# A change to a kernel

A Trainium2 kernel in raw Bass. Each change is traced through the code before it is run; then its result is given, and at the end why.

## The reference

~~~python
import numpy as np
import jax
import jax.numpy as jnp
def _softmax(x, axis=-1):
    return jax.nn.softmax(x, axis=axis)
def _gelu(x):
    return jax.nn.gelu(x, approximate=True)
def _silu(x):
    return jax.nn.silu(x)
def _sigmoid(x):
    return jax.nn.sigmoid(x)
def _layernorm(x, axis=-1, eps=1e-05):
    m = jnp.mean(x, axis=axis, keepdims=True)
    v = jnp.var(x, axis=axis, keepdims=True)
    return (x - m) / jnp.sqrt(v + eps)
def _scatter_add(tgt, idx, src, axis=0):
    return tgt.at[idx].add(src)
def _segment_sum(src, seg, n):
    return jax.ops.segment_sum(src, seg, n)
kernel_name = 'mk_adj_preln_d1_adj_r2_eeea70'
def setup_inputs(seed: int=0):
    np.random.seed(seed)
    _w = jnp.asarray
    def _rec_inputs():
        import jax
        import jax.numpy as jnp
        _gk = jax.random.key(seed)
        x = -0.0005207 + 1.001 * jax.random.normal(jax.random.fold_in(_gk, 1), (4096, 128), jnp.float32)
        _a = jax.random.bernoulli(jax.random.fold_in(_gk, 2), 0.00195312, (4096, 4096))
        adj = _a.astype(jnp.int32)
        return (x, adj)
    x, adj = _rec_inputs()
    def _L0_gnn_setup():
        import jax, jax.numpy as jnp
        import numpy as np
        ALPHA = 0.2
        MASK_VAL = -9000000000000000.0
        key = jax.random.key(seed)
        k1, k2, k3, k4 = jax.random.split(key, 4)
        N, Fin, Fout = (4096, 128, 128)
        h = jax.random.normal(k1, (N, Fin), dtype=jnp.float32)
        adj = jax.random.randint(k2, (N, N), 0, 2, dtype=jnp.int32)
        W = jax.random.normal(k3, (Fin, Fout), dtype=jnp.float32) * 0.06
        a = jax.random.normal(k4, (2 * Fout, 1), dtype=jnp.float32) * 0.06
        return {'h': h, 'adj': adj, 'W': W, 'a': a}
    _L0_gnn_all = _L0_gnn_setup()
    _L0_gnn_in = {k: v for k, v in _L0_gnn_all.items() if k in ('W', 'a')}
    del _L0_gnn_all
    return {'x': x, 'adj': adj, 'L0_gnn_W': _L0_gnn_in['W'], 'L0_gnn_a': _L0_gnn_in['a']}
def reference(x, adj, L0_gnn_W, L0_gnn_a):
    import jax
    import jax.numpy as jnp
    def _L0_gnn_ref(h, adj, W, a):
        import jax, jax.numpy as jnp
        import numpy as np
        ALPHA = 0.2
        MASK_VAL = -9000000000000000.0
        Fout = W.shape[1]
        Wh = h @ W
        a1, a2 = (a[:Fout, 0], a[Fout:, 0])
        e = (Wh @ a1)[:, None] + (Wh @ a2)[None, :]
        e = jnp.where(e > 0, e, ALPHA * e)
        e = jnp.where(adj > 0, e, MASK_VAL)
        attention = jax.nn.softmax(e, axis=1)
        h_prime = attention @ Wh
        return jax.nn.elu(h_prime)
    h = jnp.maximum(_layernorm(x, axis=-1), 0.0)
    x = x + _L0_gnn_ref(h, adj, L0_gnn_W, L0_gnn_a)
    return x
_drawn_inputs = setup_inputs
def setup_inputs(seed=0):
    import zlib
    import numpy as np
    out = dict(_drawn_inputs(seed))
    spreads = {}
    factors = {}
    for name, (base, spread) in spreads.items():
        noise = np.random.default_rng([zlib.crc32(name.encode()), seed]).standard_normal(out[name].shape)
        drawn = base * np.exp(spread * noise) if base else spread * noise
        out[name] = jnp.asarray(drawn.astype(out[name].dtype))
    for name, factor in factors.items():
        out[name] = (out[name] * factor).astype(out[name].dtype)
    return out
~~~

## The kernel

This version passes the check below. Parts that the changes do not touch are left out, as marked.

~~~python
from contextlib import ExitStack
import math
import concourse.bass as bass
from concourse import mybir
ALU = mybir.AluOpType
ACT = mybir.ActivationFunctionType
AX = mybir.AxisListType
F32 = mybir.dt.float32
F16 = mybir.dt.float16
BF16 = mybir.dt.bfloat16
I32 = mybir.dt.int32
U32 = mybir.dt.uint32
U8 = mybir.dt.uint8
P = 128
BT = 4
BLOCK = BT * P
CT = 2 * BT
CHUNK = CT * P
EPS = 1e-5
ALPHA = 0.2
B = 1.0 - ALPHA
LOG_WEIGHT = 7.5 * math.log(2.0)
LOG_VALUE = 10.0 * math.log(2.0)
SEED = 2.0 ** -50
WEIGHT_RANGE = (0.6, 60000.0)
VALUE_SQUARES = 60000.0 ** 2
VALUE_RMS = 4.0
MASKED = 9e15
RING = 4
QUARTER = 32
WORDS = 4
PT = 3
def bass_graph_attention(nc: bass.Bass, x: bass.AP, adj: bass.AP, w: bass.AP, a: bass.AP, out: bass.AP):
    N, F = x.shape
    T = N // P
    NB = N // BLOCK
    G = NB // 2
    C = N // CHUNK
    U = NB
    NA = U + U // 2
    LOADS = [*range(U)] + [n for i in range(4) for n in (U + i, NA + i)] + [*range(NA + 4, C * U)]
    AT = [LOADS.index(n) for n in range(C * U)]
    FILLED = [len([m for m in LOADS[:AT[n] + 1] if AT[m] % RING == AT[n] % RING and (m < NA) == (n < NA)]) for n in range(C * U)]
    V = F + 1
    W2 = F + 2
    VP = 160
    LO, HI = 0, 1
    BANKS = ((0, 3), (3, 6), (6, 8))
# ... lines 49 to 53 left out
    x_lin = x.rearrange("(c p t) f -> c p (t f)", p=P, t=CT)
    out_lin = out.rearrange("(c p t) f -> c p (t f)", p=P, t=CT)
    adj_set = adj.rearrange("(c h r t) (s k j) -> c s h k r t j", h=4, r=QUARTER, t=CT, k=4, j=BLOCK)
    adj_rows_v = adj.rearrange("(b p q) j -> b p q j", p=P, q=BT)
    out_rows_v = out.rearrange("(b p q) f -> b p q f", p=P, q=BT)
    with ExitStack() as ctx:
        def sb(name, shape, dt):
            return ctx.enter_context(nc.sbuf_tensor(name, shape, dt))
        def ps(name, shape, dt):
            return ctx.enter_context(nc.psum_tensor(name, shape, dt))
        def sem(name):
            return ctx.enter_context(nc.semaphore(name))
# ... lines 66 to 74 left out
        val = sb("val", [P, T, 2, VP], F16)
        val_flat = val[:].rearrange("p t e v -> p (t e v)")
        val_word = val_flat.bitcast(F32).rearrange("p (t e v) -> p t e v", t=T, e=2)
        wh_sb = sb("wh_sb", [P, T, W2], F32)
        second = sb("second", [P, 4 * CHUNK], F32)
        h_t = second[:, 0:2 * CHUNK].rearrange("p (b i) -> p b i", b=4)
        v32 = second[:, 2 * CHUNK:4 * CHUNK].rearrange("p (g t f) -> p g t f", g=2, t=CT)
        num = sb("num", [P, CT, V], F32)
        hp = sb("hp", [P, CT, F], F32)
        neg = sb("neg", [P, CT, F], F32)
        pos = v32[:, 0]
        w_sb = sb("w_sb", [P, W2], F32)
        wa_t = sb("wa_t", [P, W2], F32)
        a_sb = sb("a_sb", [2, F], F32)
        ident = sb("ident", [P, P], F32)
        ident_b = sb("ident_b", [P, P], BF16)
        log_weight = sb("log_weight", [P, 1], F32)
        log_value = sb("log_value", [P, 1], F32)
        step_bias = sb("step_bias", [P, 1], F32)
        warm = sb("warm", [P, 1], F32)
        stats = sb("stats", [P, T, 6], F32)
        twice = sb("twice", [P, T], F32)
        apart = sb("apart", [P, T], F32)
        spread_sq = sb("spread_sq", [P, T], F32)
        var4 = sb("var4", [P, T], F32)
        half_rstd = sb("half_rstd", [P, T], F32)
        minus_half = sb("minus_half", [P, CT], F32)
        gq = sb("gq", [P, 2, T], F32)
        gq_hi = sb("gq_hi", [P, 2, T], F32)
        gq_word = sb("gq_word", [P, 2, T], F32)
        dv = sb("dv", [P, T], F32)
        seed_row = sb("seed_row", [P, V], F32)
        rz = sb("rz", [P, CT], F32)
        ones = sb("ones", [P, 1], F32)
        squares = sb("squares", [P, G], F32)
        in_range = sb("in_range", [P, 2 * T + G], F32)
        above_low = sb("above_low", [P, 2 * T], F32)
        check = sb("check", [P, 2], F32)
        outside = sb("outside", [1, 2], F32)
        general = sb("general", [1, 1], I32)
        slot = [raw[:, s].rearrange("p t j -> p (t j)") for s in range(RING)]
        adj_rows = slot[1]
        score = slot[2].bitcast(F32)
        keep = slot[3].bitcast(F32)
        weights_t = keep.rearrange("p (t i) -> p t i", i=P)
        f2_row = g_row[:]
        row_max = sb("row_max", [P, 2], F32)
        row_sum = sb("row_sum", [P, 2], F32)
        x_tile, res_tile, hp_tile, pos_tile, neg_tile = hn[:, 0, 0], hn[:, 0, 1], hn[:, 0, 2], hn[:, 0, 3], hn[:, 1, 0]
        acc = ps("acc", [P, 4, 512], F32)
        mask_t = ps("mask_t", [P, 2, 2, 512], F32)
        aux = acc[:, 3, :]
        words_h = words[:].bitcast(F16).rearrange("p s (i e) -> p s i e", e=2)
        gq_word_h = gq_word[:].bitcast(F16).rearrange("p u (t e) -> p u t e", e=2)
        mask_pairs = mask[:].bitcast(BF16).rearrange("p s t (j h) -> p s t j h", h=2)
        maskt_pairs = mask_t[:].bitcast(BF16)
        maskt_quads = mask_t[:].rearrange("p s h x -> p s (h x)").bitcast(U32)
        maskt_fourths = mask_t[:].rearrange("p s h x -> p s (h x)").bitcast(U8).rearrange("p s (i e) -> p s e i", e=4)
        set_bytes = [second[:].bitcast(U8).rearrange("p (h t j) -> p h t j", h=RING, t=CT), mask]
        set_quads = [second[:].bitcast(U32), mask[:].rearrange("p h t j -> p (h t j)").bitcast(U32)]
        maskt_bytes = mask_t[:].bitcast(U8).rearrange("p s h (i e) -> p s h i e", e=2)
        def acc_tile(t):
            return acc[:, t // PT, (t % PT) * V:(t % PT + 1) * V]
        def acc_bank(k):
            t0, t1 = BANKS[k]
            return acc[:, k, 0:(t1 - t0) * V].rearrange("p (t v) -> p t v", v=V)
        def projected(bank, n):
            return bank[:, 0:n * W2].rearrange("p (t f) -> p t f", f=W2)
        def group(g):
            return slice(g * CT, (g + 1) * CT)
        def turned_bank(b):
            return mask_t[:, 1, b % 2, :]
        def rows_of(c):
            t0 = T * VP // 2 + c % 2 * CHUNK
            return val_flat.bitcast(F32)[:, t0:t0 + CHUNK].rearrange("p (t f) -> p t f", f=F)
        x_in = [sem(f"x_in{b}") for b in range(NB)]
        w_in = sem("w_in")
        raw_in = [[sem(f"raw_in{s}_{k}") for k in range(2)] for s in range(RING)]
        set_in = [sem(f"set_in{h}") for h in range(RING)]
        set_turned = sem("set_turned")
        pad_clear = sem("pad_clear")
        pad_ready = sem("pad_ready")
        val_moved = [sem(f"val_moved{k}") for k in range(2)]
        rows_in = [sem(f"rows_in{c}") for c in range(C)]
        first_bytes = sem("first_bytes")
        act_bytes = sem("act_bytes")
        turned = sem("turned")
        words_ready = sem("words_ready")
        words_free = sem("words_free")
        acc_done = sem("acc_done")
        acc_free = sem("acc_free")
        ident_ready = sem("ident_ready")
        consts = sem("consts")
        warm_ready = sem("warm_ready")
        dve_chain = sem("dve_chain")
        mean_in = sem("mean_in")
        var_ready = sem("var_ready")
        rstd_ready = sem("rstd_ready")
        hn_dve = sem("hn_dve")
        hn_act = sem("hn_act")
        hn_pool = sem("hn_pool")
        wt_ps = sem("wt_ps")
        wt_ready = sem("wt_ready")
        wa_ps = sem("wa_ps")
        wa_ready = sem("wa_ready")
        ht_ps = sem("ht_ps")
        ht_ready = sem("ht_ready")
        wh_ps = sem("wh_ps")
        wh_ready = sem("wh_ready")
        exps_ready = sem("exps_ready")
        word_ready = sem("word_ready")
        v32_first = sem("v32_first")
        v32_ready = sem("v32_ready")
        vh_ready = sem("vh_ready")
        vl_first = sem("vl_first")
        vl_ready = sem("vl_ready")
        z_ready = sem("z_ready")
        spread_ps = sem("spread_ps")
        grow_ready = sem("grow_ready")
        wh_sum = sem("wh_sum")
        mean_ps = sem("mean_ps")
        mean_ready = sem("mean_ready")
        rz_ready = sem("rz_ready")
        hp_ready = sem("hp_ready")
        neg_ready = sem("neg_ready")
        pos_ready = sem("pos_ready")
        ex_ready = sem("ex_ready")
        sum_ready = sem("sum_ready")
        res_ready = sem("res_ready")
        less_one = sem("less_one")
        last_rz = sem("last_rz")
        last_pos = sem("last_pos")
        last_ex = sem("last_ex")
        last_res = sem("last_res")
        out_done = sem("out_done")
        squares_ready = sem("squares_ready")
        check_ready = sem("check_ready")
        check_ps = sem("check_ps")
        act_done = sem("act_done")
        pool_done = sem("pool_done")
        general_ready = sem("general_ready")
        gen_spread = sem("gen_spread")
        gen_row = sem("gen_row")
        gen_in = sem("gen_in")
        gen_step = sem("gen_step")
        gen_max = sem("gen_max")
        gen_exp = sem("gen_exp")
        gen_turned = sem("gen_turned")
        gen_copied = sem("gen_copied")
        gen_prod = sem("gen_prod")
        gen_neg = sem("gen_neg")
        gen_elu = sem("gen_elu")
        gen_res = sem("gen_res")
        gen_out = sem("gen_out")
        GEN_STEPS = 10
        OUT_DMAS = C - 1 + 3
        SP_QUARTERS, ACT_QUARTERS = (0, 1), (2, 3)
        block = ctx.enter_context(nc.Block())
        def wait_bank(engine, c, k):
            if k < 2:
                engine.wait_ge(acc_done, 2 * c + k + 1)
            else:
                engine.wait_ge(words_free, U * BT * (c + 1))
        @block.sync
        def _(sp):
            def load_x(b):
                sp.dma_start(x_sb[:, b * BT:(b + 1) * BT, :], x_v[b]).then_inc(x_in[b], 16)
            def load_raw(n, k):
                rows = adj_v[0, k, n] if n < U else adj_lin[n // U, n % U][:, k * BT:(k + 1) * BT]
                i = AT[n] % RING
                sp.dma_start(raw[:, i, k * BT:(k + 1) * BT], rows).then_inc(raw_in[i][k], 16)
            def load_set(n):
                i = AT[n] % RING
                for k in SP_QUARTERS:
                    sp.dma_start(raw[k * QUARTER:(k + 1) * QUARTER, i], adj_set[n // U, n % U // 4, n % 4, k]).then_inc(set_in[i], 16)
            def move_values(b):
                k = b // 4
                sp.dma_start(val_set[b % 4 * QUARTER:(b % 4 + 1) * QUARTER, 16 * k:16 * k + 16].rearrange("p (l q) e v -> p l (q e v)", l=4),
                             val[:, b * BT:(b + 1) * BT].rearrange("p q e v -> p (q e v)")).then_inc(val_moved[k], 16)
            def load_rows(c):
                if c == 0:
                    sp.dma_start(rows_of(c).rearrange("p (b q) f -> p b (q f)", b=2), x_v[0:2].rearrange("b p q f -> p b (q f)")).then_inc(rows_in[c], 16)
                else:
                    sp.dma_start(rows_of(c).rearrange("p t f -> p (t f)"), x_lin[c]).then_inc(rows_in[c], 16)
            for b in range(4):
                load_x(b)
            load_raw(0, 0)
            for b in range(4, 6):
                load_x(b)
            load_raw(0, 1)
            for b in range(6, NB):
                load_x(b)
            for at in range(1, C * U):
                n = LOADS[at]
                if n >= NA:
                    sp.wait_ge(act_bytes, 2 * (at - RING) + 1)
                    load_set(n)
                else:
                    for k in range(2):
                        if (at, k) == (RING, 0):
                            sp.wait_ge(first_bytes, 1)
                        elif at >= RING:
                            sp.wait_ge(act_bytes, 2 * (at - RING) + (k if LOADS[at - RING] < NA else 1))
                        load_raw(n, k)
                if at == U + 1:
                    sp.wait_ge(vl_first, 2)
                    sp.wait_ge(vl_ready, G - 1)
                    sp.wait_ge(pad_ready, 2)
                    sp.wait_ge(ht_ps, NB)
                    for b in range(4, NB):
                        move_values(b)
                if at == U + 3:
                    for b in range(4):
                        move_values(b)
                if at == U + 4:
                    sp.wait_ge(words_free, 6 * BT)
                    sp.wait_ge(val_moved[1], 4 * 16)
                    load_rows(0)
                if at == 2 * U:
                    sp.wait_ge(words_free, U * BT)
                    load_rows(1)
                if at == 22:
                    sp.wait_ge(out_done, 16)
                    load_rows(2)
            sp.wait_ge(out_done, 2 * 16)
            load_rows(C - 1)
            last = out_lin[C - 1].rearrange("p (t f) -> p t f", f=F)
            for k, (t0, t1) in enumerate(BANKS):
                sp.wait_ge(last_res, k + 1)
                sp.dma_start(last[:, t0:t1], rows_of(C - 1)[:, t0:t1]).then_inc(out_done, 16)
            sp.wait_ge(general_ready, 1)
            with sp.If(sp.value_load(general[0:1, 0:1], min_val=0, max_val=1) > 0):
                sp.wait_ge(out_done, 16 * OUT_DMAS)
                with sp.Fori(0, NB) as b:
                    with sp.Fori(0, BT) as q:
                        sp.wait_ge(gen_res, b * BT + q + 1)
                        sp.nop(nofuse=True)
                        sp.dma_start(adj_rows, adj_rows_v[bass.ds(b, 1), :, bass.ds(q, 1)].rearrange("g p q j -> (g p q) j")
                                     ).then_inc(gen_in, 16)
                        sp.dma_start(x_tile, x_v[bass.ds(b, 1), :, bass.ds(q, 1)].rearrange("g p q f -> (g p q) f")
                                     ).then_inc(gen_in, 16)
                        sp.wait_ge(gen_res, b * BT + q + 2)
                        sp.nop(nofuse=True)
                        sp.dma_start(out_rows_v[bass.ds(b, 1), :, bass.ds(q, 1)].rearrange("g p q f -> (g p q) f"), res_tile
                                     ).then_inc(gen_out, 16)
                        sp.wait_ge(gen_out, (b * BT + q + 1) * 16)
                        sp.nop(nofuse=True)
            sp.wait_ge(out_done, 16 * OUT_DMAS)
        @block.gpsimd
        def _(pool):
            nc.gpsimd.memset(ident[:], 0.0).then_inc(ident_ready, 1)
            pool.wait_ge(ident_ready, 1)
            nc.gpsimd.affine_select(out=ident[:], in_=ident[:], compare_op=ALU.not_equal, fill=1.0, base=0,
                                    pattern=[[-1, P]], channel_multiplier=1).then_inc(ident_ready, 1)
            pool.wait_ge(ident_ready, 2)
            nc.gpsimd.tensor_copy(ident_b[:], ident[:]).then_inc(ident_ready, 1)
            nc.gpsimd.memset(ones[:], 1.0)
            nc.gpsimd.memset(seed_row[:], SEED).then_inc(consts, 1)
            nc.gpsimd.memset(val_word[:, :, :, V // 2:VP // 2], 0.0).then_inc(pad_clear, 1)
            pool.sem_inc(hp_ready, 1)
            def inverse_deviation(i, t0, t1):
                pool.wait_ge(var_ready, i + 1)
                nc.gpsimd.tensor_tensor(half_rstd[:, t0:t1], var4[:, t0:t1], minus_half[:, 0:t1 - t0], ALU.pow).then_inc(rstd_ready, 1)
            def centre(b):
                pool.wait_ge(mean_in, b // 2 + 2)
                pool.wait_ge(ht_ps, b - 1)
                for q in range(2, BT):
                    t = b * BT + q
                    last = nc.gpsimd.tensor_scalar(hn[:, b % 2, q], x_sb[:, t], -2.0, twice[:, t:t + 1], ALU.mult, ALU.add)
                last.then_inc(hn_pool, 1)
            def weigh(g):
                pool.wait_ge(z_ready, 2)
                if g == 2:
                    pool.wait_ge(vl_first, 2)
                if g == 3:
                    pool.wait_ge(vl_ready, 1)
                nc.gpsimd.tensor_tensor(v32[:, g % 2], wh_sb[:, group(g), 0:F],
                                        dv[:, group(g)].unsqueeze(2).broadcast_to([P, CT, F]), ALU.mult).then_inc(v32_ready, 1)
                pool.wait_ge(vh_ready, g + 2)
                nc.gpsimd.tensor_tensor(val[:, group(g), 1, 0:F], v32[:, g % 2], val[:, group(g), 0, 0:F], ALU.subtract
                                        ).then_inc(vl_ready, 1)
            inverse_deviation(0, 0, BT)
            inverse_deviation(1, BT, CT)
            for g in range(1, G):
                centre(2 * g)
                centre(2 * g + 1)
                inverse_deviation(g + 1, g * CT, (g + 1) * CT)
            for g in range(1, G):
                weigh(g)
            total = hp
            nc.gpsimd.tensor_tensor(total[:], wh_sb[:, group(0), 0:F], wh_sb[:, group(1), 0:F], ALU.add).then_inc(wh_sum, 1)
            for g in range(2, G):
                pool.wait_ge(wh_sum, g - 1)
                nc.gpsimd.tensor_tensor(total[:], total[:], wh_sb[:, group(g), 0:F], ALU.add).then_inc(wh_sum, 1)
            for i, n in enumerate((4, 2, 1)):
                pool.wait_ge(wh_sum, G - 1 + i)
                nc.gpsimd.tensor_tensor(total[:, 0:n], total[:, 0:n], total[:, n:2 * n], ALU.add).then_inc(wh_sum, 1)
            def tail(c):
                pool.wait_ge(rz_ready, c + 1)
                nc.gpsimd.tensor_tensor(hp[:], num[:, :, 0:F], rz[:].unsqueeze(2).broadcast_to([P, CT, F]), ALU.mult
                                        ).then_inc(hp_ready, 1)
                pool.wait_ge(hp_ready, c + 2)
                pool.nop(nofuse=True)
                nc.gpsimd.tensor_scalar(neg[:], hp[:], 0.0, None, ALU.min).then_inc(neg_ready, 1)
                pool.wait_ge(pos_ready, c + 1)
                pool.wait_ge(rows_in[c], 16)
                nc.gpsimd.tensor_tensor(hp[:], hp[:], rows_of(c), ALU.add).then_inc(sum_ready, 1)
                pool.wait_ge(res_ready, c + 1)
            pool.wait_ge(squares_ready, G)
            pool.wait_ge(mean_ps, 1)
            for c in range(C - 1):
                tail(c)
            pool.wait_ge(rows_in[C - 1], 16)
            nc.gpsimd.tensor_scalar(hp[:], rows_of(C - 1), -1.0, None, ALU.add).then_inc(less_one, 1)
            pool.drain().then_inc(pool_done, 1)
        @block.scalar
        def _(act):
            act.dma_start(w_sb[:, 0:F], w).then_inc(w_in, 16)
            act.dma_start(a_sb[:], a.rearrange("(k o) e -> k (o e)", k=2)).then_inc(w_in, 16)
            act.wait_ge(consts, 6)
            nc.scalar.activation(warm[:], warm[:], ACT.Exp).then_inc(warm_ready, 1)
            def centre(b):
                act.wait_ge(mean_in, b + 1 if b < 2 else b // 2 + 2)
                if b >= 2:
                    act.wait_ge(ht_ps, b - 1)
                for q in range(2) if b >= 2 else range(2, BT):
                    t = b * BT + q
                    last = nc.scalar.activation(hn[:, b % 2, q], x_sb[:, t], ACT.Identity, scale=-2.0, bias=twice[:, t:t + 1])
                last.then_inc(hn_act, 1)
            def rectify(b):
                act.wait_ge(ht_ps, b + 1)
                if b >= 4:
                    act.wait_ge(wh_ps, 3 * (b // 2 - 2) + 3)
                nc.scalar.activation(h_t[:, b % 4], turned_bank(b), ACT.Relu, scale=-1.0).then_inc(ht_ready, 1)
            def exponentials(g0, g1):
                act.wait_ge(wh_ready, 3 * g1)
                tt = slice(g0 * CT, g1 * CT)
                f1, f2 = (wh_sb[:, tt, F + u] for u in range(2))
                for row, f, scale, bias in ((gq[:, 0, tt], f1, -B, log_weight), (gq[:, 1, tt], f2, B, log_weight),
                                            (dv[:, tt], f2, ALPHA, log_value)):
                    nc.scalar.activation(row, f, ACT.Exp, scale=scale, bias=bias[:, 0:1]).then_inc(exps_ready, 1)
            def high_values(g, t0, t1):
                if g == 0:
                    act.wait_ge(v32_first, t1 // BT)
                else:
                    act.wait_ge(v32_ready, g)
                nc.scalar.copy(val[:, g * CT + t0:g * CT + t1, 0, 0:F], v32[:, g % 2, t0:t1]).then_inc(vh_ready, 1)
            def to_bytes(c, u, k):
                n = c * U + u
                i = AT[n] % RING
                act.wait_ge(raw_in[i][k], FILLED[n] * 16)
                if n >= RING:
                    act.wait_ge(turned, n - RING + 1)
                nc.scalar.activation(mask[:, u % RING, k * BT:(k + 1) * BT], raw[:, i, k * BT:(k + 1) * BT], ACT.Sign,
                                     scale=1.0, bias=step_bias[:, 0:1]).then_inc(act_bytes, 1)
            def set_to_bytes(n):
                i, h, slot_in = (n - NA) // 4, n % 4, AT[n] % RING
                act.wait_ge(set_in[slot_in], 64 * FILLED[n])
                if i == 0:
                    act.wait_ge(vl_ready, G - 1)
                    act.wait_ge(wh_ps, 3 * G)
                elif i == 1:
                    act.wait_ge(turned, U + h + 1)
                else:
                    act.wait_ge(set_turned, 4 * (i - 1))
                for k in range(2):
                    nc.scalar.activation(set_bytes[i % 2][:, h, k * BT:(k + 1) * BT], raw[:, slot_in, k * BT:(k + 1) * BT], ACT.Sign,
                                         scale=1.0, bias=step_bias[:, 0:1]).then_inc(act_bytes, 1)
            def load_set(at):
                if at >= C * U or LOADS[at] < NA:
                    return
                n, i = LOADS[at], at % RING
                act.wait_ge(act_bytes, 2 * (at - RING) + 1)
                for k in ACT_QUARTERS:
                    act.dma_start(raw[k * QUARTER:(k + 1) * QUARTER, i], adj_set[n // U, n % U // 4, n % 4, k]).then_inc(set_in[i], 16)
            def row_copy(g, k):
                act.wait_ge(spread_ps, 2 * g + k + 1)
                if g == 0:
                    nc.scalar.copy(g_row[:, k * 512:(k + 1) * 512], mask_t[:, 0, k, :]).then_inc(grow_ready, 1)
                else:
                    nc.scalar.copy(g_row[:, g * CHUNK:(g + 1) * CHUNK].rearrange("p (l q k h) -> p k l q h", l=2, q=BT, k=2)[:, k],
                                   aux.rearrange("p (q h l) -> p l q h", q=BT, l=2)).then_inc(grow_ready, 1)
            def square(g):
                if g >= 1:
                    act.wait_ge(squares_ready, g)
                nc.scalar.activation(neg[:], val[:, group(g), 0, 0:F], ACT.Square, accum_out=squares[:, g:g + 1]
                                     ).then_inc(squares_ready, 1)
            centre(0)
            centre(1)
            act.wait_ge(wt_ps, 1)
            nc.scalar.copy(wa_t[:], aux[:, 0:W2]).then_inc(wt_ready, 1)
            rectify(0)
            act.wait_ge(wa_ps, 1)
            nc.scalar.copy(w_sb[:, F:W2], aux[:, F:W2]).then_inc(wa_ready, 1)
            rectify(1)
            centre(2)
            centre(3)
            exponentials(0, 1)
            rectify(2)
            rectify(3)
            row_copy(0, 0)
            row_copy(0, 1)
            high_values(0, 0, BT)
            to_bytes(0, 0, 1)
            centre(4)
            centre(5)
            rectify(4)
            rectify(5)
            high_values(0, BT, CT)
            centre(6)
            centre(7)
            to_bytes(0, 1, 0)
            rectify(6)
            rectify(7)
            to_bytes(0, 1, 1)
            exponentials(1, G)
            to_bytes(0, 2, 0)
            to_bytes(0, 2, 1)
            high_values(1, 0, CT)
            to_bytes(0, 3, 0)
            high_values(2, 0, CT)
            to_bytes(0, 3, 1)
            high_values(3, 0, CT)
            for i in range(2 * (G - 1)):
                row_copy(1 + i // 2, i % 2)
                to_bytes(0, 4 + i // 2, i % 2)
            load_set(U + 1)
            to_bytes(0, 7, 0)
            to_bytes(0, 7, 1)
            act.wait_ge(vh_ready, 2 + G - 1)
            for g in range(G):
                square(g)
            def tail(c):
                act.wait_ge(neg_ready, c + 1)
                nc.scalar.activation(hp[:], hp[:], ACT.Relu).then_inc(pos_ready, 1)
                nc.scalar.activation(neg[:], neg[:], ACT.Exp).then_inc(ex_ready, 1)
            def store(c):
                act.wait_ge(res_ready, c + 1)
                if c == 0:
                    act.dma_start(out_v[c].rearrange("p b q f -> p b (q f)"),
                                  rows_of(c).rearrange("p (b q) f -> p b (q f)", b=2)).then_inc(out_done, 16)
                else:
                    act.dma_start(out_lin[c], rows_of(c).rearrange("p t f -> p (t f)")).then_inc(out_done, 16)
            for at in range(U, C * U):
                n = LOADS[at]
                if n < NA:
                    for k in range(2):
                        to_bytes(1, n % U, k)
                else:
                    set_to_bytes(n)
                load_set(at - 1 + RING)
                if at == 14:
                    tail(0)
                if at == 16:
                    store(0)
                if at == 23:
                    tail(1)
                if at == 27:
                    store(1)
            tail(2)
            store(2)
            nc.scalar.activation(warm[:], warm[:], ACT.Exp).then_inc(warm_ready, 1)
            act.drain().then_inc(act_done, 1)
            for k, (t0, t1) in enumerate(BANKS):
                act.wait_ge(last_rz, k + 1)
                if k < 2:
                    for t in range(t0, t1):
                        last = nc.scalar.activation(pos[:, t], num[:, t, 0:F], ACT.Relu, scale=rz[:, t:t + 1])
                    last.then_inc(last_pos, 1)
                for t in range(t0, t1):
                    last = nc.scalar.activation(neg[:, t], num[:, t, 0:F], ACT.Exp, scale=rz[:, t:t + 1])
                last.then_inc(last_ex, 1)
            act.wait_ge(general_ready, 1)
            with act.If(act.value_load(general[0:1, 0:1], min_val=0, max_val=1) > 0):
                act.sem_inc(gen_row, 1)
                with act.Fori(0, T) as t:
                    act.wait_ge(gen_spread, t + 1)
                    nc.scalar.copy(f2_row[:, bass.ds(t * P, P)], acc[:, 1, 0:P]).then_inc(gen_row, 1)
                with act.Fori(0, T) as t:
                    act.wait_ge(gen_max, t + 1)
                    nc.scalar.activation(score, score, ACT.Exp, bias=row_max[:, 1:2], accum_out=row_sum[:, 0:1]
                                         ).then_inc(gen_exp, 1)
                    act.wait_ge(gen_neg, t + 1)
                    nc.scalar.activation(neg_tile, neg_tile, ACT.Exp).then_inc(gen_elu, 1)
        @block.vector
        def _(dve):
            links = [0]
            def link(ins):
                links[0] += 1
                ins.then_inc(dve_chain, 1)
                dve.wait_ge(dve_chain, links[0])
            nc.vector.memset(log_weight[:], LOG_WEIGHT).then_inc(consts, 1)
            nc.vector.memset(log_value[:], LOG_VALUE).then_inc(consts, 1)
            nc.vector.memset(step_bias[:], -0.5).then_inc(consts, 1)
            nc.vector.memset(warm[:], 0.0).then_inc(consts, 1)
            nc.vector.memset(minus_half[:], -0.5).then_inc(consts, 1)
            def row_halves(b):
                dve.wait_ge(x_in[b], 16)
                for t in range(b * BT, (b + 1) * BT):
                    last = nc.vector.bn_stats(stats[:, t, :], x_sb[:, t, :])
                return last
            def moments(i, t0, t1):
                tt = slice(t0, t1)
                nc.vector.tensor_tensor(twice[:, tt], stats[:, tt, 1], stats[:, tt, 4], ALU.add).then_inc(mean_in, 1)
                link(nc.vector.tensor_tensor(apart[:, tt], stats[:, tt, 1], stats[:, tt, 4], ALU.subtract))
                nc.vector.scalar_tensor_tensor(spread_sq[:, tt], stats[:, tt, 2], F * EPS, stats[:, tt, 5], ALU.add, ALU.add)
                link(nc.vector.tensor_tensor(apart[:, tt], apart[:, tt], apart[:, tt], ALU.mult))
                nc.vector.scalar_tensor_tensor(var4[:, tt], spread_sq[:, tt], 4.0 / F, apart[:, tt], ALU.mult, ALU.add
                                               ).then_inc(var_ready, 1)
            def centre(b):
                dve.wait_ge(mean_in, b + 1)
                for q in range(2):
                    t = b * BT + q
                    last = nc.vector.tensor_scalar(hn[:, b % 2, q], x_sb[:, t], -2.0, twice[:, t:t + 1], ALU.mult, ALU.add)
                last.then_inc(hn_dve, 1)
            def keep_projected(g, k):
                t0, t1 = BANKS[k]
                tt = slice(g * CT + t0, g * CT + t1)
                dve.wait_ge(wh_ps, 3 * g + k + 1)
                dve.wait_ge(rstd_ready, g + 2 if g else 1 + (t1 > BT))
                nc.vector.tensor_tensor(wh_sb[:, tt], projected(acc[:, k, :], t1 - t0),
                                        half_rstd[:, tt].unsqueeze(2).broadcast_to([P, t1 - t0, W2]), ALU.mult).then_inc(wh_ready, 1)
            def make_words(g0, g1, exps):
                tt = slice(g0 * CT, g1 * CT)
                dve.wait_ge(exps_ready, exps - 1)
                link(nc.vector.tensor_scalar(gq_hi[:, :, tt].bitcast(U32), gq[:, :, tt].bitcast(U32), 0xFFFFE000, None,
                                             ALU.bitwise_and))
                nc.vector.tensor_copy(gq_word_h[:, :, tt, HI], gq_hi[:, :, tt]).then_inc(word_ready, 1)
                nc.vector.tensor_tensor(gq_word_h[:, :, tt, LO], gq[:, :, tt], gq_hi[:, :, tt], ALU.subtract).then_inc(word_ready, 1)
            def split_weights_sums(g0, g1, exps):
                tt = slice(g0 * CT, g1 * CT)
                dve.wait_ge(exps_ready, exps)
                dve.wait_ge(pad_clear, 1)
                link(nc.vector.tensor_copy(val[:, tt, 0, F], dv[:, tt]))
                nc.vector.tensor_tensor(val[:, tt, 1, F], dv[:, tt], val[:, tt, 0, F], ALU.subtract).then_inc(z_ready, 1)
                dve.wait_ge(word_ready, 4 if g0 else 2)
                nc.vector.tensor_copy(val_word[:, tt, 0, V // 2 + 1], gq_word[:, 1, tt]).then_inc(pad_ready, 1)
            def first_values(k):
                tt = slice(k * BT, (k + 1) * BT)
                dve.wait_ge(exps_ready, 3)
                nc.vector.tensor_tensor(v32[:, 0, tt], wh_sb[:, tt, 0:F], dv[:, tt].unsqueeze(2).broadcast_to([P, BT, F]), ALU.mult
                                        ).then_inc(v32_first, 1)
            def first_low_values(k):
                tt = slice(k * BT, (k + 1) * BT)
                dve.wait_ge(vh_ready, k + 1)
                nc.vector.tensor_tensor(val[:, tt, 1, 0:F], v32[:, 0, tt], val[:, tt, 0, 0:F], ALU.subtract).then_inc(vl_first, 1)
            def turn_set(n):
                i, m = (n - NA) // 4, n % 4
                if m == 0:
                    dve.wait_ge(act_bytes, 2 * AT[n + 3] + 1)
                dve.wait_ge(words_ready, 4 * (n - 1))
                nc.vector.transpose(maskt_quads[:, n % 2].rearrange("p (t h r) -> p t h r", h=4, r=QUARTER),
                                    set_quads[i % 2].rearrange("p (h t j m) -> p m t h j", h=4, t=CT, m=4)[:, m]).then_inc(set_turned, 1)
            def weights(c, u, q):
                n = c * U + u
                if q == 0:
                    if n < NA:
                        dve.wait_ge(turned, n + 1)
                    else:
                        dve.wait_ge(set_turned, n - NA + 1)
                        if n in (NA, 2 * U):
                            dve.wait_ge(val_moved[u // 4], 4 * 16)
                if n >= 1:
                    dve.wait_ge(words_free, 4 * n + q - WORDS + 1)
                t = u * BT + q
                if n < NA:
                    word, bytes_t = gq_word[:, 1, t:t + 1], maskt_bytes[:, u % 2, q // 2, :, q % 2]
                else:
                    word, bytes_t = word_set[:, t, 0, V // 2 + 1:V // 2 + 2], maskt_fourths[:, u % 2, q]
                nc.vector.scalar_tensor_tensor(words[:, q], g_row[:, c * CHUNK:(c + 1) * CHUNK], word, bytes_t, ALU.max, ALU.mult
                                               ).then_inc(words_ready, 1)
            def take_sums(c):
                dve.wait_ge(hp_ready, c + 1)
                for k, (t0, t1) in enumerate(BANKS):
                    wait_bank(dve, c, k)
                    nc.vector.tensor_tensor(num[:, t0:t1], acc_bank(k), seed_row[:].unsqueeze(1).broadcast_to([P, t1 - t0, V]), ALU.add
                                            ).then_inc(acc_free, 1)
                dve.wait_ge(acc_free, 3 * c + 3)
                nc.vector.reciprocal(rz[:], num[:, :, F]).then_inc(rz_ready, 1)
            def result(c):
                dve.wait_ge(ex_ready, c + 1)
                dve.wait_ge(sum_ready, c + 1)
                nc.vector.scalar_tensor_tensor(rows_of(c), neg[:], -1.0, hp[:], ALU.add, ALU.add
                                               ).then_inc(res_ready, 1)
            for b in range(2):
# ... lines 660 to 704 left out
            for c in range(1, C):
                dve.wait_ge(grow_ready, 2 * c + 2)
                for u in range(U):
                    for q in range(BT):
# ... lines 709 to 712 left out
                        if (u, q) == (0, 2):
                            take_sums(c - 1)
                        if (u, q) == ((3, 2) if c == 1 else (4, 3)):
                            result(c - 1)
            dve.wait_ge(squares_ready, G)
            W = 2 * T
# ... lines 719 to 724 left out
            def last_result(k):
                t0, t1 = BANKS[k]
                dve.wait_ge(last_ex, k + 1)
                nc.vector.scalar_tensor_tensor(rows_of(C - 1)[:, t0:t1], neg[:, t0:t1], 1.0, hp[:, t0:t1], ALU.min, ALU.add
                                               ).then_inc(last_res, 1)
            dve.wait_ge(less_one, 1)
# ... lines 731 to 757 left out
                    def then(ins):
                        step[0] += 1
                        ins.then_inc(gen_step, 1)
                        dve.wait_ge(gen_step, t * GEN_STEPS + step[0])
# ... lines 762 to 787 left out
        def _(pe):
            pe.wait_ge(ident_ready, 3)
            pe.wait_ge(consts, 6)
            def turn_x(b):
                pe.wait_ge(hn_act, b + 1)
                if b < 2:
                    pe.wait_ge(hn_dve, b + 1)
                else:
                    pe.wait_ge(hn_pool, b - 1)
                    pe.wait_ge(ht_ready, b - 1)
                for q in range(BT):
                    last = nc.tensor.transpose(turned_bank(b)[:, q * P:(q + 1) * P], hn[:, b % 2, q], ident[:])
                last.then_inc(ht_ps, 1)
            def project(g, k):
                t0, t1 = BANKS[k]
                pe.wait_ge(ht_ready, 2 * g + 1 + (t1 > BT))
                if g >= 1:
                    pe.wait_ge(wh_ready, 3 * (g - 1) + k + 1)
                bank = projected(acc[:, k, :], PT)
                for t in range(t0, t1):
                    last = nc.tensor.matmul(bank[:, t - t0], h_t[:, (2 * g + t // BT) % 4, (t % BT) * P:(t % BT + 1) * P], w_sb[:],
                                            start=True, stop=True)
                last.then_inc(wh_ps, 1)
            def spread_words(g, k):
                pe.wait_ge(word_ready, 4 if g else 2)
                bank = mask_t[:, 0, k, :] if g == 0 else aux
                for q in range(BT):
                    t = g * CT + k * BT + q
                    last = nc.tensor.transpose(bank[:, q * P:(q + 1) * P], gq_word[:, 0, t:t + 1].broadcast_to([P, P]), ident[:])
                last.then_inc(spread_ps, 1)
            def turn(c, u):
                n = c * U + u
                pe.wait_ge(act_bytes, 2 * AT[n] + 1)
                if n >= 2:
                    pe.wait_ge(words_ready, 4 * (n - 1))
                for h in range(2):
                    for t in range(CT):
                        last = nc.tensor.transpose(maskt_pairs[:, u % 2, h, t * P:(t + 1) * P], mask_pairs[:, u % RING, t, :, h], ident_b[:])
                last.then_inc(turned, 1)
            def product(c, u, q):
# ... lines 828 to 831 left out
                if n in (NA, 2 * U) and q == 0:
                    pe.wait_ge(val_moved[u // 4], 4 * 16)
                v = val if n < NA else val_set
                for t in range(CT):
                    if first and t % PT == 0:
                        if c == 0:
                            pe.wait_ge(wh_ready, 3 * (G - 1) + t // PT + 1)
                        else:
                            pe.wait_ge(acc_free, 3 * (c - 1) + t // PT + 1)
                    high = words_h[:, q, t * P:(t + 1) * P, HI]
# ... lines 842 to 862 left out
            def keep_awake(n):
                for _ in range(n):
                    nc.tensor.matmul(mask_t[:, 0, 0, :], ident_b[:], ident_b[:].unsqueeze(1).broadcast_to([P, BT, P]), start=True, stop=True)
# ... lines 866 to 923 left out
            for c in range(1, C):
                for u in range(U):
                    if (c, u) == (C - 1, U - 1):
                        last_product()
                    else:
                        if c * U + u + 1 < NA:
                            turn(c, u + 1)
# ... lines 931 to 954 left out
_INS = ['x', 'adj', 'L0_gnn_W', 'L0_gnn_a']
_OUTS = [((4096, 128), 'float32')]
def kernel(**inputs):
# ... lines 958 to 963 left out
    for name in _INS:
        a = _np.ascontiguousarray(inputs[name])
        arrays[f"in_{name}_dram"] = a
        args.append(nc.dram_tensor(f"in_{name}_dram", a.shape, _mybir.dt.from_np(a.dtype), kind="ExternalInput").ap())
    for i, (shape, dtype) in enumerate(_OUTS):
        dt = _mybir.dt.from_np(_np.dtype(dtype))
        args.append(nc.dram_tensor(f"out_{i}_dram", shape, dt, kind="ExternalOutput").ap())
# ... lines 971 to 975 left out
~~~

## The check

Each version is built for the chip and then run in the instruction-level simulator with its race detector on. The run must end, and the outputs must be finite and agree with the reference within bounds. A version can fail by a data race, a semaphore race, a deadlock, NaN or inf, wrong values, a read of memory that it has not written, or a refusal by the build. The simulator fills memory that was never written with NaN and refuses most reads of bytes that still belong to an earlier tile.

## Change 1, to the kernel above

~~~diff
--- before.py
+++ after.py
@@ -207,6 +207,7 @@
         last_ex = sem("last_ex")
         last_res = sem("last_res")
         out_done = sem("out_done")
+        out_early = [sem(f"out_early{c}") for c in range(2)]
         squares_ready = sem("squares_ready")
         check_ready = sem("check_ready")
         check_ps = sem("check_ps")
@@ -227,8 +228,8 @@
         gen_res = sem("gen_res")
         gen_out = sem("gen_out")
         GEN_STEPS = 10
-        OUT_DMAS = C - 1 + 3
-        SP_QUARTERS, ACT_QUARTERS = (0, 1), (2, 3)
+        OUT_DMAS = 1 + 3
+        SP_QUARTERS, ACT_QUARTERS = (0, 2, 1, 3), ()
         block = ctx.enter_context(nc.Block())
         def wait_bank(engine, c, k):
             if k < 2:
@@ -294,9 +295,9 @@
                     sp.wait_ge(words_free, U * BT)
                     load_rows(1)
                 if at == 22:
-                    sp.wait_ge(out_done, 16)
+                    sp.wait_ge(out_early[0], 16)
                     load_rows(2)
-            sp.wait_ge(out_done, 2 * 16)
+            sp.wait_ge(out_early[1], 16)
             load_rows(C - 1)
             last = out_lin[C - 1].rearrange("p (t f) -> p t f", f=F)
             for k, (t0, t1) in enumerate(BANKS):
@@ -512,9 +513,9 @@
                 act.wait_ge(res_ready, c + 1)
                 if c == 0:
                     act.dma_start(out_v[c].rearrange("p b q f -> p b (q f)"),
-                                  rows_of(c).rearrange("p (b q) f -> p b (q f)", b=2)).then_inc(out_done, 16)
+                                  rows_of(c).rearrange("p (b q) f -> p b (q f)", b=2)).then_inc(out_early[c], 16)
                 else:
-                    act.dma_start(out_lin[c], rows_of(c).rearrange("p t f -> p (t f)")).then_inc(out_done, 16)
+                    act.dma_start(out_lin[c], rows_of(c).rearrange("p t f -> p (t f)")).then_inc(out_early[c] if c < 2 else out_done, 16)
             for at in range(U, C * U):
                 n = LOADS[at]
                 if n < NA:
~~~

### Trace

1. The diff, hunk by hunk.
- Hunk 1 adds two semaphores, `out_early0` and `out_early1`.
- Hunk 2 sets `OUT_DMAS` from 6 to 4. It gives SP the quarters (0, 2, 1, 3) of each `adj_set` load and ACT none. This touches `raw`, `set_in[i]` and `act_bytes`.
- Hunk 3 makes SP wait on `out_early[0]` before `load_rows(2)` and on `out_early[1]` before `load_rows(3)`.
- Hunk 4 makes `store(0)` and `store(1)` increment `out_early[c]`; `store(2)` keeps `out_done`.

2. Constants: T=32, NB=8, G=4, C=4, U=8, NA=12, RING=4. LOADS is 0..7, then 8,12,9,13,10,14,11,15, then 16..31. So `at` 9, 11, 13, 15 and 16..31 are set loads; `at` 8, 10, 12, 14 are row loads. Two more semaphores is small growth against the 256 on the core, of which some are reserved.

3. Count on `set_in`. Before: two SP DMAs and two ACT DMAs per set, 64 in all. After: four SP DMAs, 64 in all. The wait `act.wait_ge(set_in[slot_in], 64 * FILLED[n])` still matches: slot 1 has `at`=9 (64), 13 (128), 17 (192), up to 29 (384). The quarters (0, 2, 1, 3) cover partitions 0..127 once each, and index `k` selects both destination and source. ACT calls `load_set` at `at`=9 and at `at - 1 + RING` = 11..34, of which 11, 13, 15, 16..31 are sets; SP's loop covers the same sets. SP is a legal HWDGE issuer for these plain copies.

4. Can two fills of a slot be in flight on one `set_in[i]`? SP issues fill `at` after `sp.wait_ge(act_bytes, 2 * (at - RING) + 1)`. For `at`=13 that is 19 increments, made by a conversion of load 9, which follows ACT's wait for `set_in[1]` at 64. The earlier fill has therefore landed in full before the next is issued.

5. Does `2 * (at - RING) + 1` cover both halves of the slot's old contents? A set load writes all `CT` rows of `raw[:, i]`, so both conversions of load `at - 4` must be complete. In ACT's printed list for loads 0..7 the first call is `to_bytes(0, 0, 1)`; there is no `to_bytes(0, 0, 0)`, and the first half is signalled through `first_bytes`. Load 0 adds 1, each later load adds 2. After load m in LOADS order the count is 2m+1. For `at`=9, m=5 gives 11, and the wait is 2·5+1 = 11. For `at`=16, m=12 gives 25 = 2·12+1. For `at`=31, m=27 gives 55 = 2·27+1. All increments come from ACT activations on completion, and ACT's queue is strict FIFO, so the count names those instructions. Quarters 2 and 3 sit behind the same value that ACT's `load_set` used.

6. What else did ACT's position give quarters 2 and 3? ACT issued them later in its program, after the conversion calls of load `at - 3`. Are there other readers of `raw` that relied on this? The printed readers are `to_bytes` and `set_to_bytes`, closed in step 5, and the aliases `adj_rows`, `score`, `keep` in the general branch. That branch on SP follows the whole load loop and `general_ready`. The first-half reader of slot 0 is in omitted lines; SP waits `first_bytes` at `at`=4, before any set load. ACT's `load_set` now holds only its wait on `act_bytes`, which its own earlier activations meet.

7. Deadlock from the move? SP already supplied half of every `set_in` fill, so ACT already depended on SP reaching each `load_set(n)`. No new edge appears. At `at`=22 SP waits for `store(0)`, which ACT issues at `at`=16; of SP, conversion 16 and `store(0)` need nothing that it issues after load 16, and `load_rows(0)` is at `at`=12. After the loop SP waits for `store(1)`, issued at ACT's `at`=27, needing `load_rows(1)` from `at`=16. Both can be met.

8. `out_early[0]`. `rows_of(c)` uses `c % 2`, so chunk 2 overwrites chunk 0's buffer. One DMA, `store(0)`, increments it by 16; `sp.wait_ge(out_early[0], 16)` precedes `load_rows(2)`. A single producer and a full count: the read of the buffer is finished before the overwrite. `out_early[1]` is the same for `store(1)` and `load_rows(3)`.

9. `out_done`. The increments now are `store(2)` (16) and three `last` stores (48), 64 in all. `16 * OUT_DMAS` = 64. Both waits, inside the If and at the end, ask for the total, which no subset can meet. No intermediate wait on `out_done` remains in the printed lines.

10. Does the end of the kernel still cover stores 0 and 1? SP waits `out_early[0]` at `at`=22 and `out_early[1]` after the loop, both before its final `out_done` wait. All six output DMAs have landed when SP finishes. The general branch's writes to `out_rows_v` on SP follow the same three waits, so they are ordered after every earlier store to `out`.

11. Did the old `out_done >= 32` wait carry `store(2)`? `load_rows(3)` writes buffer 1, and `store(2)` reads buffer 0. The two ranges are disjoint: offsets `T*VP//2` = 2560 and 2560+1024 words. `load_rows(3)` also needs Pool's and DVE's accesses to chunk 1's rows finished: `store(1)` follows `act.wait_ge(res_ready, 2)`, `result(1)` follows `sum_ready` 2, and `out_early[1]` follows the store. That chain closes it.

12. Other engines in the general branch that wait on `out_done` or use `OUT_DMAS` could lie in omitted lines (DVE 731–787, PE 931–954; `kernel`, `product` and `last_product` are partly left out). They are not guessed at. The aliases used there, `score`, `keep` and `hn`, are not the `rows_of` buffers.

13. Issue order among SP DMAs. The four quarter DMAs write disjoint partition ranges, so their completion order does not matter. The Trainium skill, "DMA: Bandwidth & Descriptors", warns that DMAs sharing a semaphore can fill each other's counts; here only the full 64·FILLED is awaited, and step 4 keeps the next fill out. Mixed use of a slot: `at`=12 (row load, slot 0) is followed by `at`=16 (set load, slot 0) behind `act_bytes` 25, with separate semaphores `raw_in` and `set_in`.

14. Weighing. No fault was found in the printed lines. The counts of `set_in` (64 per fill), `out_early` (16 each) and `out_done` (64) agree with their waits, and no cycle is added. The riskiest new access is SP's write of quarters 2 and 3 of `raw[:, i]`, now earlier than before; `sp.wait_ge(act_bytes, 2 * (at - RING) + 1)` closes it, since that count includes both conversions of the slot's previous load. The version is expected to pass.

Verdict before the run: it passes the check (chance of passing: 90 in 100).

### Result

The version passed the check. It also gave the right result on a Trainium2 chip.

## Why change 1 passed

A near version failed with a semaphore race:

~~~text
SemaphoreRace: Activation (I-678) increments semaphore 180:out_done from 32 to 48 and is not ordered after SP (I-220)'s wait for it >= 32, which can be met by Activation (I-656) (incremented it to 32) and also by this update: on hardware the wait may pass after either.
~~~

From that version to this one:

~~~diff
--- before.py
+++ after.py
@@ -208,4 +208,5 @@
         last_res = sem("last_res")
         out_done = sem("out_done")
+        out_early = [sem(f"out_early{c}") for c in range(2)]
         squares_ready = sem("squares_ready")
         check_ready = sem("check_ready")
@@ -228,5 +229,5 @@
         gen_out = sem("gen_out")
         GEN_STEPS = 10
-        OUT_DMAS = C - 1 + 3
+        OUT_DMAS = 1 + 3
         SP_QUARTERS, ACT_QUARTERS = (0, 2, 1, 3), ()
         block = ctx.enter_context(nc.Block())
@@ -295,7 +296,7 @@
                     load_rows(1)
                 if at == 22:
-                    sp.wait_ge(out_done, 16)
+                    sp.wait_ge(out_early[0], 16)
                     load_rows(2)
-            sp.wait_ge(out_done, 2 * 16)
+            sp.wait_ge(out_early[1], 16)
             load_rows(C - 1)
             last = out_lin[C - 1].rearrange("p (t f) -> p t f", f=F)
@@ -513,7 +514,7 @@
                 if c == 0:
                     act.dma_start(out_v[c].rearrange("p b q f -> p b (q f)"),
-                                  rows_of(c).rearrange("p (b q) f -> p b (q f)", b=2)).then_inc(out_done, 16)
+                                  rows_of(c).rearrange("p (b q) f -> p b (q f)", b=2)).then_inc(out_early[c], 16)
                 else:
-                    act.dma_start(out_lin[c], rows_of(c).rearrange("p t f -> p (t f)")).then_inc(out_done, 16)
+                    act.dma_start(out_lin[c], rows_of(c).rearrange("p t f -> p (t f)")).then_inc(out_early[c] if c < 2 else out_done, 16)
             for at in range(U, C * U):
                 n = LOADS[at]
~~~

The place most open to a fault was SP's wait before `load_rows(C - 1)`. In the near version it is `sp.wait_ge(out_done, 2 * 16)`, and `store(0)`, `store(1)` and `store(2)` all add 16 to `out_done`. The message names increments to 32 (I-656) and to 48 (I-678), by count `store(1)` and `store(2)`. If `store(1)` is late on some DMA engines, increments of `store(2)` from other engines can fill the count, and `load_rows(3)` could overwrite the buffer that `store(1)` still reads (not run).

The original kernel has the same wait. There ACT's last quarter DMAs increment `set_in[3]` after `store(1)`, behind `act_bytes` 55, and the conversion at `at`=31 awaits them before `store(2)`. That likely gave the order, and `ACT_QUARTERS = ()` removed it; the message does not name this. ACT never waits on `out_done` in the printed lines.

The rule comes from the message and from the Trainium skill, "DMA: Bandwidth & Descriptors": DMAs in flight on one semaphore can fill each other's counts, so a wait for less than the total is safe only where each increment that it does not count is ordered after the wait or after the increments that it counts. The passing version gives each early store its own semaphore. `sp.wait_ge(out_early[1], 16)` has one producer, and `out_early[0]` likewise. `out_done` keeps `store(2)` and three `last` stores, 64 in all, and is awaited only at `16 * OUT_DMAS` with `OUT_DMAS = 1 + 3`.

The trace in hindsight. Steps 8 and 9 decided it: one producer per `out_early[c]`, and `out_done` awaited only at its total, 64. Step 5's counts (11, 25, 55) recount correctly.

Steps 6 and 11 missed the link. Step 6 asked what ACT's position gave the quarters but looked at readers of `raw`, not at what ordered `store(2)`. Step 11 tested buffer overlap, not whether `store(2)` could meet the old wait at 32. Step 14 therefore ranked the `raw` write as riskiest; the near version failed on `out_done`.

Steps 5, 6 and 12 rested on left-out lines (`first_bytes`, other users of `out_done`). The pass shows no fault there in this run.

To carry over. When DMA issues are moved off an engine, recheck each wait for a partial count on a semaphore that several DMAs of that engine increment, such as `out_done` at `2 * 16`: ask whether a later DMA can still fill the count. A wait with one producer, or for the full total, closes the question.
